# A change to a kernel

A Trainium2 kernel in raw Bass. Each change is traced through the code before it is run; then its result is given, and at the end why.

## The inputs

From the reference program:

~~~python
kernel_name = 'mk_lm_tower_d1_tok_ids1024_r4_ac8eb6'
~~~

The reference program's inputs, by name, type and shape:

~~~text
x: int32 [2, 2048]
L0_tok_emb: float32 [8000, 256]
L0_tok_wq: float32 [256, 256]
L0_tok_bq: float32 [256]
L0_tok_wk: float32 [256, 256]
L0_tok_bk: float32 [256]
L0_tok_wv: float32 [256, 256]
L0_tok_bv: float32 [256]
L0_tok_wo: float32 [256, 256]
L0_tok_bo: float32 [256]
L0_attn_f_in_w: float32 [1024, 256]
L0_attn_f_conv_w: float32 [512, 4]
L0_attn_f_conv_b: float32 [512]
L0_attn_f_xproj_w: float32 [48, 512]
L0_attn_f_dt_w: float32 [512, 16]
L0_attn_f_dt_b: float32 [512]
L0_attn_f_A_log: float32 [512, 16]
L0_attn_f_D: float32 [512]
L0_attn_f_out_w: float32 [256, 512]
L0_attn_b_in_w: float32 [1024, 256]
L0_attn_b_conv_w: float32 [512, 4]
L0_attn_b_conv_b: float32 [512]
L0_attn_b_xproj_w: float32 [48, 512]
L0_attn_b_dt_w: float32 [512, 16]
L0_attn_b_dt_b: float32 [512]
L0_attn_b_A_log: float32 [512, 16]
L0_attn_b_D: float32 [512]
L0_attn_b_out_w: float32 [256, 512]
L0_ffn_U1: float32 [256, 64]
L0_ffn_V1: float32 [64, 1024]
L0_ffn_b1: float32 [1024]
L0_ffn_U2: float32 [1024, 64]
L0_ffn_V2: float32 [64, 256]
L0_ffn_b2: float32 [256]
~~~

## The kernel

This version passes the check below. Parts that the changes do not touch are left out, as marked.

~~~python
import concourse.bass as bass
from concourse import mybir
from contextlib import ExitStack, contextmanager
import numpy as np
FP32 = mybir.dt.float32
BF16 = mybir.dt.bfloat16
I32 = mybir.dt.int32
U32 = mybir.dt.uint32
ALU = mybir.AluOpType
ACT = mybir.ActivationFunctionType
AX = mybir.AxisListType
P = 128
B, S, D = 2, 2048, 256
T = B * S
VOCAB = 8000
H, DK = 16, 16
HG = 4
G = B * H // HG
PARTS = 3
# ... lines 20 to 23 left out
CH = 512
NC = S // CH
NT = S // P
KD = D // P
VW = 32
LN_EPS = 1e-5
DI, DS, DC, R = 512, 16, 4, 16
ND = DI // P
# ... lines 32 to 37 left out
def semaphores(nc):
    taken = []
    def sem(name, start=ONE):
        taken.append(nc.alloc_semaphore(name=name))
        if start:
            nc.sync.sem_inc(taken[-1], start)
        return taken[-1]
    yield sem
    nc.clear_and_free_semaphores(taken)
# ... lines 47 to 52 left out
def embed_and_project(nc, sem, x, emb, weights, biases, q_scr, k_scr, v_all):
    with ExitStack() as ctx:
        def sb(name, shape, dt):
            return ctx.enter_context(nc.sbuf_tensor(name, shape, dt))
        def pb(name, shape, dt):
            return ctx.enter_context(nc.psum_tensor(name, shape, dt))
        ident = sb("p_ident", [P, P], FP32)
# ... lines 60 to 71 left out
        parts = [sb(f"p_parts{n}", [P, 2, PARTS, KD, CH], BF16) for n in "qk"]
# ... lines 73 to 76 left out
        w_in = sem("w_in")
# ... lines 78 to 94 left out
        with nc.Block() as block:
            @block.sync
            def _(sp):
                sp.dma_start(ids_i[:, :], x.rearrange("b (n p) -> (b n) p", p=P)).then_inc(ids_in, 16)
                for w, src in zip(w_sb, weights):
                    sp.dma_start(w[:, :, :], src.rearrange("(k p) n -> p k n", p=P)).then_inc(w_in, 16)
                for bc, src in zip(b_col, biases):
                    sp.dma_start(bc[:, :], src.rearrange("(k p) -> p k", p=P),
                                 allow_slow_non_contiguous=True).then_inc(w_in, 16)
                sp.dma_start(bv_row[:, :], biases[2].partition_broadcast(P)).then_inc(w_in, 16)
                for b, c, n, buf in chunks(sp):
                    for a, scr in enumerate((q_scr, k_scr)):
                        sp.wait_ge(parts_ok[a], ONE + n + 1)
                        for i in range(PARTS):
                            dst = scr[i, bass.ds(b, 1), :, bass.ds(c * CH, CH)].rearrange("b (k p) s -> p (b k) s", p=P)
                            sp.dma_start(dst, parts[a][:, buf, i]).then_inc(stored[a][buf], 16)
# ... lines 111 to 127 left out
            def _(pe):
                pe.wait_ge(ident_ok, ONE + 1)
                pe.wait_ge(ids_step, ONE + 4)
                nc.tensor.transpose(ps_t[:, 0, 0:NI], ids_f[:, 3], ident[0:NI, 0:NI]).then_inc(ids_col, 1)
                pe.wait_ge(ids_ok, ONE + 1)
                pe.wait_ge(w_in, ONE + 96)
# ... lines 134 to 160 left out
            def _(act):
                act.wait_ge(w_in, ONE + 96)
                for b, c, n, buf in chunks(act):
                    act.wait_ge(ht_ps, ONE + n + 1)
                    nc.scalar.activation(hT[:, buf], ps_t[:, :, :], ACT.Copy).then_inc(ht_ok, 1)
                    for a in range(2):
                        act.wait_ge(mm_done[a], ONE + n + 1)
                        act.wait_ge(parts_ok[a], ONE + n)
                        for m in range(KD):
                            nc.scalar.activation(full[a][:, m], ps_qk[a][:, m], ACT.Identity,
                                                 bias=b_col[a][:, m:m + 1]).then_inc(full_ok[a], 1)
            @block.vector
            def _(dve):
# ... lines 174 to 176 left out
                nc.vector.tensor_scalar(ids_f[:, 1], ids_f[:, 0], 0.0, float(VOCAB), ALU.is_lt, ALU.mult).then_inc(ids_step, 1)
                dve.wait_ge(ids_step, ONE + 2)
                nc.vector.tensor_tensor(ids_f[:, 2], ids_f[:, 0], ids_f[:, 1], ALU.add).then_inc(ids_step, 1)
# ... lines 180 to 183 left out
                dve.wait_ge(w_in, ONE + 96)
                for b, c, n, buf in chunks(dve):
                    for a in range(2):
                        dve.wait_ge(full_ok[a], ONE + KD * n + KD)
                        dve.wait_ge(stored[a][buf], ONE + (n - buf) * 8 * PARTS)
                        part = [parts[a][:, buf, i] for i in range(PARTS)]
                        done = (n * 2 + a) * 3
                        nc.vector.tensor_copy(part[0], full[a][:, :, :]).then_inc(step, 1)
                        dve.wait_ge(step, ONE + done + 1)
                        nc.vector.tensor_tensor(rest[:, :, :], full[a][:, :, :], part[0], ALU.subtract).then_inc(step, 1)
                        dve.wait_ge(step, ONE + done + 2)
                        nc.vector.tensor_copy(part[1], rest[:, :, :]).then_inc(step, 1)
                        dve.wait_ge(step, ONE + done + 3)
                        nc.vector.tensor_tensor(part[2], rest[:, :, :], part[1], ALU.subtract).then_inc(parts_ok[a], 1)
                        dve.wait_ge(parts_ok[a], ONE + n + 1)
                    dve.wait_ge(v_mm, ONE + n + 1)
                    for g in range(H // HG):
                        cols = slice(g * HG * DK, (g + 1) * HG * DK)
# ... lines 202 to 206 left out
def weight_transposes(nc, sem, sb, ident, banks, dirs, win_scr, xp_scr, dtw_scr, ow_scr):
    win = sb("w_in", [P, 2, 2 * DI // P, D], FP32)
# ... lines 209 to 218 left out
    for z in range(2):
# ... lines 220 to 223 left out
        for k in range(ND):
            cols = slice(k * P, (k + 1) * P)
# ... lines 226 to 231 left out
    def load(eng):
        for z, w in enumerate(dirs):
            eng.dma_start(win[:, z], w["in_w"].rearrange("(m p) k -> p m k", p=P)).then_inc(loaded, 16)
# ... lines 235 to 239 left out
    def transpose(pe, i):
        src, rows, cols, _ = blocks[i]
# ... lines 242 to 245 left out
        nc.tensor.transpose(banks[i % len(banks)][0:cols, 0:rows], src, ident[0:rows, 0:rows]).then_inc(transposed, 1)
    def copy(act, i):
        _, rows, cols, dsts = blocks[i]
# ... lines 249 to 254 left out
    def store(eng):
        eng.wait_ge(copied, ONE + len(blocks))
        for z in range(2):
            eng.dma_start(win_scr[z].rearrange("(k p) m -> p k m", p=P), win_t[:, z]).then_inc(stored, 16)
# ... lines 259 to 262 left out
def attention(nc, sem, q_scr, k_scr, v_all, o_scr, weights):
    with ExitStack() as ctx:
        def sb(name, shape, dt):
            return ctx.enter_context(nc.sbuf_tensor(name, shape, dt))
# ... lines 267 to 273 left out
        ident = sb("a_ident", [P, P], BF16)
# ... lines 275 to 308 left out
        def bank(i):
# ... lines 310 to 323 left out
        with nc.Block() as block:
# ... lines 325 to 373 left out
            def _(pool):
# ... lines 375 to 380 left out
                nc.gpsimd.tensor_copy(ident32[:, :], ident[:, :]).then_inc(ident32_ok, 1)
# ... lines 382 to 413 left out
            def _(pe):
# ... lines 415 to 431 left out
                def transpose_neg(m, read):
# ... lines 433 to 435 left out
                    nc.tensor.transpose(ps_n, neg_parts[:, :, :].rearrange("p a m -> p (a m)"),
                                        ident[:, :]).then_inc(neg_ps, 1)
# ... lines 438 to 442 left out
                def chunk(g, buf, c, v_buf, m_buf, m_c, with_neg):
                    e = g * NC + c
                    pe.wait_ge(neg_in, ONE + 16 * PARTS * (e + 1))
                    taken = 0
# ... lines 447 to 452 left out
                    for t in range(NT):
                        maximum()
                        for half in range(2):
                            pe.wait_ge(exped, ONE + e * NT * 2 + t * 2 + half + 1)
# ... lines 457 to 506 left out
            def _(act):
                def copy_neg(m):
                    act.wait_ge(neg_ps, ONE + m + 1)
                    act.wait_ge(neg_in, ONE + 16 * PARTS * m)
                    nc.scalar.activation(neg_rows[:, :], ps_n, ACT.Copy).then_inc(neg_t, 1)
                def copy_out(e):
                    act.wait_ge(pv_done, ONE + NT * e)
                    act.wait_ge(o_stored, ONE + 16 * HG * (e - 1))
                    nc.scalar.activation(o_sb[:, :], ps_o[:, :], ACT.Copy).then_inc(o_copied, 1)
                def chunk(g, c, first, with_neg):
                    e = g * NC + c
                    for t in range(NT):
                        if t >= 1 or not first:
                            act.wait_ge(pv_done, ONE + e * NT + t - 1)
                        for half in range(2):
                            if with_neg and t == 3 and half == 1:
                                copy_neg(e + 1)
                            act.wait_ge(scored, ONE + e * NT * 2 + t * 2 + half + 1)
# ... lines 525 to 544 left out
            def _(dve):
                def maxima(m):
                    for i in range(BLK):
# ... lines 548 to 550 left out
                        nc.vector.reduce_max(mx[:, i // NC, i % NC:i % NC + 1], bank(i), AX.X).then_inc(m_maxed, 1)
# ... lines 552 to 563 left out
        last = nc.vector.bn_stats(stats[:, t], h[:, t])
# ... lines 565 to 568 left out
        last = nc.vector.bn_aggr(mv[:, t], stats[:, t])
# ... lines 570 to 574 left out
        last = nc.vector.tensor_scalar(xn[:, t], h[:, t], mv[:, t, 0:1], rstd[:, t:t + 1], ALU.subtract, ALU.mult)
# ... lines 576 to 592 left out
def attention_out(nc, sem, o_scr, inv_scr, wo, bo, h_scr, xn_scr):
    with ExitStack() as ctx:
        def sb(name, shape, dt):
            return ctx.enter_context(nc.sbuf_tensor(name, shape, dt))
        def pb(name, shape, dt):
            return ctx.enter_context(nc.psum_tensor(name, shape, dt))
        ident = sb("o_ident", [P, P], FP32)
        w = sb("o_w", [P, KD, D], FP32)
        bias = sb("o_bias", [P, D], FP32)
# ... lines 602 to 614 left out
        w_in, cleared, ident_ok = sem("o_w_in"), sem("o_cleared"), sem("o_ident_ok")
# ... lines 616 to 622 left out
        with nc.Block() as block:
            @block.sync
            def _(sp):
                sp.dma_start(w[:, :, :], wo.rearrange("(k p) n -> p k n", p=P)).then_inc(w_in, 16)
                sp.dma_start(bias[:, :], bo.partition_broadcast(P)).then_inc(w_in, 16)
# ... lines 628 to 646 left out
            def _(pe):
                pe.wait_ge(w_in, ONE + 32)
                pe.wait_ge(ident_ok, ONE + 1)
                def transposes(n, buf):
                    pe.wait_ge(xn_ok, ONE + n + 1)
                    pe.wait_ge(t_ok, ONE + n - buf)
                    for t in range(4):
                        for k in range(KD):
                            last = nc.tensor.transpose(ps_t[:, buf, k, t * P:(t + 1) * P], xn[:, buf, t, k * P:(k + 1) * P],
                                                       ident[:, :])
# ... lines 657 to 667 left out
            def _(act):
# ... lines 669 to 676 left out
                for b, c, n, buf in batch_chunks(act):
                    act.wait_ge(mv_ok, ONE + n + 1)
                    nc.scalar.activation(std[:, :], mv[:, :, 1], ACT.Sqrt, bias=eps[:, :]).then_inc(std_ok, 1)
                    act.wait_ge(t_ps, ONE + n + 1)
                    act.wait_ge(x_stored[buf], ONE + (n - buf) * 8)
                    nc.scalar.activation(xt[:, buf], ps_t[:, buf], ACT.Copy).then_inc(t_ok, 1)
# ... lines 683 to 690 left out
            def _(dve):
                def scale(n, buf):
                    dve.wait_ge(in_ok[buf], ONE + (n - buf) * 32 + 64)
                    dve.wait_ge(h_ps, ONE + n - buf)
                    nc.vector.tensor_tensor(o_n[:, buf], o_in[:, buf], inv[:, buf], ALU.mult).then_inc(on_ok, 1)
                def norm(n, buf):
                    dve.wait_ge(h_ps, ONE + n + 1)
                    dve.wait_ge(h_stored[buf], ONE + (n - buf) * 8)
                    nc.vector.tensor_tensor(h[:, buf], ps_h[:, buf], bias[:, None, :].to_broadcast([P, 4, D]),
                                            ALU.add).then_inc(h_ok, 1)
                    dve.wait_ge(h_ok, ONE + n + 1)
                    dve.wait_ge(t_ps, ONE + n - buf)
                    normalize(nc, dve, h[:, buf], stats, mv, std[:, :], rstd[:, :], xn[:, buf], (step, mv_ok, std_ok, xn_ok), n)
                dve.wait_ge(sums_in, ONE + 16 * NC)
                nc.vector.reciprocal(sums[:, :], sums[:, :]).then_inc(inv_ok, 1)
                dve.wait_ge(w_in, ONE + 32)
                in_steps(dve, scale, norm)
NX = 2
# ... lines 709 to 715 stand in the diff
def mamba(nc, sem, dirs, win_scr, xp_scr, dtw_scr, xn_scr, y_scr, c_scr):
    with ExitStack() as ctx:
        def sb(name, shape, dt):
            return ctx.enter_context(nc.sbuf_tensor("m_" + name, shape, dt))
        def pb(name, shape, dt):
            return ctx.enter_context(nc.psum_tensor("m_" + name, shape, dt))
        def s_(name):
            return sem("m_" + name, 0)
        STEPS = 2 * B * NC
        LAST = STEPS * TILES
        def where(s):
            z, b, p = s // (B * NC), s // NC % B, s % NC
            return z, b, p, (NC - 1 - p if z else p)
        ident = sb("ident", [P, P], FP32)
        win = sb("win", [P, KD, 2 * DI], FP32)
        wxp = sb("wxp", [P, 2, ND, XPW], FP32)
        wdt = sb("wdt", [XPW, 2, DI], FP32)
# ... lines 733 to 743 stand in the diff
        proj = sb("proj", [XPW, 2, CH], FP32)
        bt = sb("bt", [P, 2, NTB, DS], FP32)
        delta = sb("delta", [P, 2, ND, CH], FP32)
        du = sb("du", [P, ND, CH], FP32)
        dut = sb("dut", [P, 2, NTB, DI], FP32)
        cb = sb("cb", [P, 2, CQ, CH], FP32)
        bu = sb("bu", [P, NBU, NTB, DI], FP32)
        da = sb("da", [P, NDA, CH], FP32)
        hs = sb("hs", [P, NHS, CH], FP32)
        g = sb("g", [P, NG, CH], FP32)
        carry = sb("carry", [P, DS, ND], FP32)
        ps_y = pb("ps_y", [P, ND, CH], FP32)
# ... lines 756 to 762 stand in the diff
        capped, e_ok, ln_ok, halo_ok = s_("capped"), s_("e_ok"), s_("ln_ok"), s_("halo_ok")
        c_out, c_in = s_("c_out"), [s_("c_in0"), s_("c_in1")]
# ... lines 765 to 778 stand in the diff
                eng.wait_ge(conved, u * ND + j - CONV + 1)
            elif DELTA <= j < Z:
# ... lines 781 to 805 stand in the diff
                def load_xn(s):
                    z, b, p, c = where(s)
                    if s >= 2:
# ... lines 809 to 820 stand in the diff
                def load_c(s, h):
                    n = s * (DS // CQ) + h
                    if n >= 2:
                        sp.wait_ge(g_ok, (n - 1) * CQ * ND)
                    if h == 0:
                        sp.wait_ge(c_out, 16 * (s + 1))
                    sp.dma_start(cb[:, n % 2], c_scr[s % 2, h * CQ:(h + 1) * CQ].partition_broadcast(P)).then_inc(c_in[n % 2], 16)
                def store_y(s):
                    z, b, p, c = where(s)
# ... lines 830 to 836 stand in the diff
                        sp.dma_start(cols[:, z, i], w[name].rearrange("(k p) -> p k", p=P),
                                     allow_slow_non_contiguous=True).then_inc(w_in, 16)
                    sp.dma_start(a_cur[:, z], w["A_log"].rearrange("(k p) n -> p k n", p=P)).then_inc(w_in, 16)
                    sp.dma_start(wxp[:, z], xp_scr[z]).then_inc(w_in, 16)
                    for first in (X_DT, X_DT2):
                        sp.dma_start(wdt[first:first + R, z], dtw_scr[z]).then_inc(w_in, 16)
                load_xn(1)
                store_c(0)
                load_c(0, 0)
                for s in range(STEPS):
# ... lines 847 to 852 stand in the diff
                            store_c(s + 1)
# ... lines 854 to 860 stand in the diff
                sp.wait_ge(stored, 16 * STEPS)
# ... lines 862 to 867 stand in the diff
                    if s:
                        pool.wait_ge(filled, number[s - 1, DUT + NTB - 1] + 1)
                    for dt in range(ND):
                        last = nc.gpsimd.tensor_tensor(du[:, dt], delta[:, s % 2, dt], xc[:, s % 2, dt], ALU.mult)
                    last.then_inc(du_ok, 1)
                make_du(0)
                for t in range(LAST):
                    s, k = divmod(t, TILES)
                    n = k // ND
                    quarter = s * (DS // CQ) + n // CQ
                    if k % (CQ * ND) == 0:
                        pool.wait_ge(c_in[quarter % 2], 16 * (quarter // 2 + 1))
                    if t >= NG:
# ... lines 881 to 886 stand in the diff
            def _(pe):
                def fill(s, j, part):
                    z, b, p, c = where(s if s < STEPS else 0)
                    q, f = s % 2, number[s, j]
                    bank = ps_a[:, f % NA]
                    first, final = part == 0, part == parts[j] - 1
                    if f >= NA and first:
                        evacuated(pe, f - NA)
# ... lines 895 to 904 stand in the diff
                        if dt == 0:
                            pe.wait_ge(y_ok, (s - 1) * ND)
                        for tb in range(NTB):
                            last = nc.tensor.transpose(bank[:, tb * P:(tb + 1) * P], zs[:, q, tb, dt * P:(dt + 1) * P], ident[:, :])
# ... lines 909 to 925 stand in the diff
                        last = nc.tensor.matmul(bank[0:XPW], wxp[:, z, part], xc[:, q, part], start=first, stop=final)
                    elif j == BT:
                        pe.wait_ge(taken, takes[s, PROJ])
                        for tb in range(NTB):
                            last = nc.tensor.transpose(bank[:, tb * DS:(tb + 1) * DS], proj[X_B:X_B + DS, q, tb * P:(tb + 1) * P],
                                                       ident[X_B:X_B + DS, X_B:X_B + DS])
                    elif j < Z:
                        dt = j - DELTA
                        rows = slice(X_DT2, X_DT2 + R) if dt % 2 else slice(X_DT, X_DT + R)
                        last = nc.tensor.matmul(bank, wdt[rows, z, dt * P:(dt + 1) * P], proj[rows, q], start=True, stop=True)
                    else:
                        tb = j - DUT
                        if tb == 0:
                            pe.wait_ge(du_ok, s + 1)
                        for dt in range(ND):
                            last = nc.tensor.transpose(bank[:, dt * P:(dt + 1) * P], du[:, dt, tb * P:(tb + 1) * P], ident[:, :])
                    if final:
                        last.then_inc(filled, 1)
# ... lines 944 to 950 stand in the diff
                        last = nc.tensor.transpose(ps_x[:, t % NX, tb * P:(tb + 1) * P],
                                                   bu[:, (s * DS + n) % NBU, tb, i * P:(i + 1) * P], ident[:, :])
                    last.then_inc(bu_ps, 1)
                def add(t):
                    s, k = divmod(t, TILES)
                    n, i = divmod(k, ND)
                    if n == 0 and s:
                        pe.wait_ge(y_ok, (s - 1) * ND + i + 1)
                    pe.wait_ge(g_ok, t + 1)
                    for tb in range(NTB):
                        last = nc.tensor.matmul(ps_y[:, i, tb * P:(tb + 1) * P], g[:, t % NG, tb * P:(tb + 1) * P], ident[:, :],
# ... lines 962 to 988 stand in the diff
            def _(act):
                def take(s, j):
# ... lines 991 to 1006 stand in the diff
                        nc.scalar.activation(ysb[:, j - YT], bank, ACT.Copy).then_inc(taken, 1)
                    elif j == PROJ:
                        if s >= 2:
                            act.wait_ge(c_out, 16 * (s - 1))
                        nc.scalar.activation(proj[:, q], bank[0:XPW], ACT.Copy).then_inc(taken, 1)
                    elif j == BT:
                        nc.scalar.activation(bt[:, q].rearrange("p t n -> p (t n)"), bank[:, 0:NTB * DS], ACT.Copy).then_inc(taken, 1)
                    elif j < DUT:
                        nc.scalar.activation(zs[:, q, j - Z], bank, ACT.Copy).then_inc(taken, 1)
                    else:
# ... lines 1017 to 1023 stand in the diff
                def softplus(s, half):
                    dts = slice(half * 2, half * 2 + 2)
                    act.wait_ge(capped, s * ND + half * 2 + 2)
                    nc.scalar.activation(delta[:, s % 2, dts], delta[:, s % 2, dts], ACT.Exp).then_inc(e_ok, 1)
                    act.wait_ge(e_ok, s * 2 + half + 1)
                    nc.scalar.activation(delta[:, s % 2, dts], delta[:, s % 2, dts], ACT.Ln, bias=1.0).then_inc(ln_ok, 1)
                def stage_a(s, j):
                    if j == SILU:
                        if s < STEPS:
                            silu_x(s)
                        if s:
                            silu_z(s - 1)
                        nc.scalar.preload_act_table_set("natural_log_exp_and_others")
                    elif j >= SOFTPLUS:
                        if s < STEPS:
                            softplus(s, j - SOFTPLUS)
                    elif (s, j) in number:
                        take(s, j)
                act.wait_ge(w_in, 16 * 16)
# ... lines 1043 to 1054 stand in the diff
                act.wait_ge(a_ok, 1)
                for tb in range(NTB):
                    turn(0, tb)
                for t in range(LAST):
                    s, k = divmod(t, TILES)
                    n, i = divmod(k, ND)
                    z, q = where(s)[0], s % 2
                    if k == 0:
                        act.wait_ge(delta_ok, (s + 1) * ND)
                    if s * DS + n + 1 < STEPS * DS:
                        turn(s * DS + n + 1, i)
# ... lines 1066 to 1073 stand in the diff
            def _(dve):
                def take_conv(s, j):
                    z, b, p, c = where(s)
                    q, f = s % 2, number[s, j]
# ... lines 1078 to 1085 stand in the diff
                        dve.wait_ge(du_ok, s - 1)
                    dve.wait_ge(filled, f + 1)
                    nc.vector.tensor_scalar(delta[:, q, dt], ps_a[:, f % NA], cols[:, where(s)[0], 1, dt:dt + 1], CAP, ALU.add, ALU.min
                                            ).then_inc(capped, 1)
                def join(s, dt):
                    q, f = s % 2, number[s, DELTA + dt]
                    dve.wait_ge(ln_ok, s * 2 + dt // 2 + 1)
                    nc.vector.scalar_tensor_tensor(out=delta[:, q, dt], in0=ps_a[:, f % NA], scalar=cols[:, where(s)[0], 1, dt:dt + 1],
                                                   in1=delta[:, q, dt], op0=ALU.add, op1=ALU.max).then_inc(delta_ok, 1)
                def stage_a(s, j):
                    if j >= JOIN:
                        join(s, j - JOIN)
                    elif j >= DELTA:
                        cap(s, j - DELTA)
                    else:
                        take_conv(s, j)
                def gate(s, i):
                    dve.wait_ge(z_ok, s + 1)
                    dve.wait_ge(summed, s * TILES + (DS - 1) * ND + i + 1)
                    gated = zs[:, s % 2, :, i * P:(i + 1) * P]
                    nc.vector.tensor_tensor(gated, ps_y[:, i].rearrange("p (t d) -> p t d", d=P), gated, ALU.mult).then_inc(y_ok, 1)
                dve.wait_ge(w_in, 16 * 16)
# ... lines 1108 to 1121 stand in the diff
                    n, i = divmod(k, ND)
                    rev = slice(None, None, -1) if z else slice(None)
                    end = 0 if z else CH - 1
                    if t >= NHS:
                        dve.wait_ge(g_ok, t - NHS + 1)
                    if p and i == 0:
                        dve.wait_ge(carry_ok, (s // NC * (NC - 1) + p - 1) * DS + n + 1)
                    dve.wait_ge(da_ok, t + 1)
                    dve.wait_ge(bu_ps, t + 1)
                    nc.vector.tensor_tensor_scan(hs[:, t % NHS, rev], da[:, t % NDA, rev], ps_x[:, t % NX, rev],
                                                 carry[:, n, i:i + 1] if p else 0.0, ALU.mult, ALU.add).then_inc(h_ok, 1)
                    if i == ND - 1 and p < NC - 1:
                        first = t % NHS - (ND - 1)
                        dve.wait_ge(h_ok, t + 1)
# ... lines 1136 to 1143 stand in the diff
    NF = FF // P
    NY = 2 * DI // P
    NCH = T // CH
    with ExitStack() as ctx:
        def sb(name, shape, dt):
            return ctx.enter_context(nc.sbuf_tensor("ffn_" + name, shape, dt))
        def pb(name, shape, dt):
            return ctx.enter_context(nc.psum_tensor("ffn_" + name, shape, dt))
        ident = sb("ident", [P, P], FP32)
# ... lines 1153 to 1175 left out
        def s_(name, start=ONE):
            return sem("ffn_" + name, start)
        w_in, cleared, ident_ok, eps_ok = s_("w_in"), s_("cleared"), s_("ident_ok"), s_("eps_ok")
        wo_in = s_("wo_in")
        y_in = [s_("y_in0"), s_("y_in1")]
        h_ps, h_ok = s_("h_ps"), s_("h_ok")
        step, mv_ok, std_ok, xn_ok = s_("step"), s_("mv_ok"), s_("std_ok"), s_("xn_ok")
        t_ps, t_ok, p_ps, p_ok = s_("t_ps"), s_("t_ok"), s_("p_ps"), s_("p_ok")
        g_ps, g_ok, q_ps, q_ok, o_ps = s_("g_ps"), s_("g_ok"), s_("q_ps"), s_("q_ok"), s_("o_ps")
        hb_ok, res_ok = s_("hb_ok"), s_("res_ok")
        stored = [s_("stored0"), s_("stored1")]
# ... lines 1187 to 1192 left out
        with nc.Block() as block:
# ... lines 1194 to 1210 left out
            def _(pe):
# ... lines 1212 to 1226 left out
                def body(n, buf, last_chunk):
# ... lines 1228 to 1236 left out
                    def down(k):
                        pe.wait_ge(g_ok, ONE + n * NF + k + 3)
                        return nc.tensor.matmul(ps_pq[:, :], wu2[:, k], hid[:, buf, k], start=k == 0, stop=k == NF - 1)
                    for m in range(NF):
                        pe.wait_ge(g_ok, ONE + n * NF + m + 1)
# ... lines 1242 to 1256 left out
                pe.wait_ge(w_in, ONE + 6 * 16)
# ... lines 1258 to 1261 left out
            def _(act):
                def root(n):
                    act.wait_ge(mv_ok, ONE + n + 1)
                    nc.scalar.activation(std[:, :], mv[:, :, 1], ACT.Sqrt, bias=eps[:, :]).then_inc(std_ok, 1)
                def copy_t(n):
                    act.wait_ge(t_ps, ONE + n + 1)
                    nc.scalar.activation(xt[:, :, :], ps_t[:, :, :], ACT.Copy).then_inc(t_ok, 1)
                def body(n, buf, last_chunk):
                    act.wait_ge(p_ps, ONE + n + 1)
                    nc.scalar.activation(pt[:, :], ps_pq[:, :], ACT.Copy).then_inc(p_ok, 1)
                    for m in range(NF):
# ... lines 1273 to 1275 left out
                        nc.scalar.activation(hid[:, buf, m], ps_g[m % 2][:, :], ACT.Gelu_apprx_tanh,
                                             bias=bias1[:, m:m + 1]).then_inc(g_ok, 1)
                    act.wait_ge(q_ps, ONE + n + 1)
                    nc.scalar.activation(qt[:, :], ps_pq[:, :], ACT.Copy).then_inc(q_ok, 1)
# ... lines 1280 to 1284 left out
                act.dma_start(bias2[:, :], b2.partition_broadcast(P)).then_inc(w_in, 16)
                act.dma_start(wu1[:, :, :], u1.rearrange("(k p) r -> p k r", p=P)).then_inc(w_in, 16)
                act.dma_start(bias1[:, :], b1.rearrange("(k p) -> p k", p=P), allow_slow_non_contiguous=True).then_inc(w_in, 16)
                act.dma_start(wv1[:, :], v1).then_inc(w_in, 16)
                act.dma_start(wu2[:, :, :], u2.rearrange("(k p) r -> p k r", p=P)).then_inc(w_in, 16)
                act.dma_start(wv2[:, :], v2).then_inc(w_in, 16)
                act.wait_ge(eps_ok, ONE + 1)
                act.wait_ge(w_in, ONE + 6 * 16)
                act.sem_inc(g_ok, 2)
# ... lines 1294 to 1299 left out
            def _(dve):
                def norm(n, buf):
                    dve.wait_ge(h_ps, ONE + n + 1)
                    dve.wait_ge(y_in[buf], ONE + (n - buf) * 24 + 48)
                    nc.vector.tensor_tensor(h[:, buf], ps_h[:, :, :], h[:, buf], ALU.add).then_inc(h_ok, 1)
# ... lines 1305 to 1307 left out
                    nc.vector.tensor_tensor(res[:, buf], h[:, buf], bias2[:, None, :].to_broadcast([P, 4, D]),
                                            ALU.add).then_inc(hb_ok, 1)
                def finish(n, buf):
                    dve.wait_ge(hb_ok, ONE + n + 1)
                    dve.wait_ge(o_ps, ONE + n + 1)
                    nc.vector.tensor_tensor(res[:, buf], ps_h[:, :, :], res[:, buf], ALU.add).then_inc(res_ok, 1)
# ... lines 1314 to 1317 left out
                dve.wait_ge(w_in, ONE + 6 * 16)
                norm(0, 0)
                chunks(dve, body)
def lm_tower(nc, a, out):
# ... lines 1322 to 1330 left out
    win_scr = scratch("win_scr", [2, D, 2 * DI], FP32)
# ... lines 1332 to 1337 left out
    with nc.sbuf_tensor("v_all", [P, B, H // HG, NT, HG * DK], FP32) as v_all:
# ... lines 1339 to 1341 left out
        with semaphores(nc) as sem:
            attention(nc, sem, q_scr, k_scr, v_all, o_scr, (dirs, win_scr, xp_scr, dtw_scr, ow_scr))
    with semaphores(nc) as sem:
        attention_out(nc, sem, o_scr, inv_scr, a["L0_tok_wo"], a["L0_tok_bo"], h_scr, xn_scr)
    with semaphores(nc) as sem:
        mamba(nc, sem, dirs, win_scr, xp_scr, dtw_scr, xn_scr, y_scr, c_scr)
# ... lines 1348 to 1364 left out
~~~

## The check

Each version is built for the chip and then run in the instruction-level simulator with its race detector on. The run must end, and the outputs must be finite and agree with the reference within bounds. A version can fail by a data race, a semaphore race, a deadlock, NaN or inf, wrong values, a read of memory that it has not written, or a refusal by the build. The simulator fills memory that was never written with NaN and refuses most reads of bytes that still belong to an earlier tile.

## Change 1, to the kernel above

~~~diff
--- before.py
+++ after.py
@@ -709,7 +709,8 @@
 NA = 2
 TILES = ND * DS
 NTB = CH // P
-NDA, NHS, NG, NBU = 5, 8, 4, 3
+NDA, NHS, NG, NBU = 7, 8, 5, 3
+HB = DC - 1
 LAG = 4
 CQ = 2
 CAP = 20.0
@@ -733,11 +734,10 @@
         conv_w = sb("conv_w", [P, 2, ND, DC], FP32)
         cols = sb("cols", [P, 2, 3, ND], FP32)
         a_cur = sb("a_cur", [P, 2, ND, DS], FP32)
-        taps = sb("taps", [P, 2, ND, DC, P], FP32)
-        skips = sb("skips", [P, 2, ND, P], FP32)
+        taps = sb("taps", [P, 2, ND, DC - 1, P], FP32)
         xn = sb("xn", [P, 2, KD, CH], FP32)
-        xh = sb("xh", [P, ND, CH], FP32)
-        halo = sb("halo", [P, ND, DC - 1], FP32)
+        xh = sb("xh", [P, ND, HB + CH + HB], FP32)
+        nothing = sb("nothing", [P, ND, HB], FP32)
         xc = sb("xc", [P, 2, ND, CH], FP32)
         zs = sb("zs", [P, 2, NTB, DI], FP32)
         ysb = sb("ysb", [P, ND, CH], FP32)
@@ -756,7 +756,7 @@
         ps_x = pb("ps_x", [P, NX, CH], FP32)
         ps_a = pb("ps_a", [P, NA, CH], FP32)
         cleared, ident_ok = sem("m_cleared"), sem("m_ident_ok")
-        w_in, win_in, xn_in = s_("w_in"), s_("win_in"), [s_("xn_in0"), s_("xn_in1")]
+        w_in, win_x, win_z, xn_in = s_("w_in"), s_("win_x"), s_("win_z"), [s_("xn_in0"), s_("xn_in1")]
         taps_ok, a_exp, a_ok = s_("taps_ok"), s_("a_exp"), s_("a_ok")
         filled, taken, conved = s_("filled"), s_("taken"), s_("conved")
         z_ok, x_ok, delta_ok, du_ok = s_("z_ok"), s_("x_ok"), s_("delta_ok"), s_("du_ok")
@@ -765,14 +765,41 @@
         bt_ok, da_ok, bu_ps, h_ok, carry_ok = s_("bt_ok"), s_("da_ok"), s_("bu_ps"), s_("h_ok"), s_("carry_ok")
         g_ok, summed, y_ok = s_("g_ok"), s_("summed"), s_("y_ok")
         stored = s_("stored")
+        bt_dve, half_ok, zero_ok = s_("bt_dve"), s_("half_ok"), s_("zero_ok")
         XH, CONV, YT, PROJ, BT, DELTA, Z, DUT = 0, 4, 8, 12, 13, 14, 18, 22
         FILLS = 26
-        sequence = [*range(XH, YT), *range(PROJ, Z), *range(YT, PROJ), Z, *range(DUT, DUT + NTB), *range(Z + 1, DUT)]
-        order = [(u, j) for u in range(STEPS + 2) for j in sequence
-                 if (2 <= u if YT <= j < PROJ else u < STEPS)]
+        PE_AT = {XH: (-8, -7), XH + 1: (-6, -5), XH + 2: (-3, -2), XH + 3: (0, 1),
+                 CONV: (4, 5, 6), CONV + 1: (8, 9, 10), CONV + 2: (12, 13, 14), CONV + 3: (16, 17, 18),
+                 YT: (20,), YT + 1: (21,), YT + 2: (24,), YT + 3: (25,), PROJ: (26, 27, 28, 29),
+                 Z: (30, 31), BT: (32,), DELTA: (35,), DELTA + 1: (35,), DELTA + 2: (40,), DELTA + 3: (40,),
+                 Z + 1: (46, 47), Z + 2: (48, 49), Z + 3: (50, 51),
+                 DUT: (52,), DUT + 1: (53,), DUT + 2: (54,), DUT + 3: (55,)}
+        SILU, SOFTPLUS = FILLS, FILLS + 2
+        ACT_AT = {XH: -3, XH + 1: -1, XH + 2: 2, XH + 3: 5, SILU: 24, YT: 25, YT + 1: 26, YT + 2: 28, YT + 3: 29,
+                  PROJ: 33, Z: 35, BT: 36, SOFTPLUS: 39, SOFTPLUS + 1: 45,
+                  Z + 1: 51, Z + 2: 53, Z + 3: 55, DUT: 56, DUT + 1: 57, DUT + 2: 58, DUT + 3: 59}
+        JOIN = FILLS
+        DVE_AT = {CONV: 6, CONV + 1: 10, CONV + 2: 14, CONV + 3: 18,
+                  DELTA: 35, DELTA + 1: 36, JOIN: 38, JOIN + 1: 39,
+                  DELTA + 2: 40, DELTA + 3: 41, JOIN + 2: 43, JOIN + 3: 44}
+        DU_AT = 44
+        GATE_AT = 2
+        SKIP_AT = (2, 5, 8, 13)
+        parts = {j: len(PE_AT[j]) for j in PE_AT}
+        def exists(u, j):
+            return 2 <= u if YT <= j < PROJ else u < STEPS
+        order = sorted(((u, j) for u in range(STEPS + 2) for j in PE_AT if exists(u, j)),
+                       key=lambda x: (x[0] * TILES + PE_AT[x[1]][0], x[1]))
         by_act = [(u, j) for u, j in order if not (CONV <= j < YT or DELTA <= j < Z)]
         number = {x: f for f, x in enumerate(order)}
         takes = {x: f + 1 for f, x in enumerate(by_act)}
+        def due(at, slot):
+            found = [(u, j) for j, k in at.items() for u in range(STEPS + 2) if (u - 1) * TILES + k == slot]
+            return sorted(found, key=lambda x: x[1])
+        def by_dve(m):
+            return m % 2 == 1
+        def scaled_by_act(m):
+            return (m + 1) * NTB - (m + 1) // 2
         def evacuated(eng, f):
             u, j = order[f]
             if CONV <= j < YT:
@@ -781,25 +808,6 @@
                 eng.wait_ge(delta_ok, u * ND + j - DELTA + 1)
             else:
                 eng.wait_ge(taken, takes[u, j])
-        parts = {j: KD if j < CONV or Z <= j < DUT else DC if j < YT else ND if j == PROJ else 1 for j in sequence}
-        PE_FROM = {0: XH, 2: XH + 1, 4: XH + 2, 6: XH + 3,
-                   8: CONV, 12: CONV + 1, 16: CONV + 2, 20: CONV + 3,
-                   28: PROJ, 33: BT, 34: DELTA, 40: DELTA + 2,
-                   44: YT, 45: YT + 1, 46: YT + 2, 47: YT + 3, 48: Z,
-                   50: DUT, 51: DUT + 1, 52: DUT + 2, 53: DUT + 3, 54: Z + 1, 56: Z + 2, 58: Z + 3}
-        PE_AT = {k + part: (j, part) for k, j in PE_FROM.items() for part in range(parts[j])}
-        SKIP_AT = 5
-        SILU, SOFTPLUS = FILLS, FILLS + 1
-        ACT_AT = {5: XH, 7: XH + 1, 9: XH + 2, 11: XH + 3,
-                  27: SILU, 35: PROJ, 37: BT, 39: SOFTPLUS, 45: SOFTPLUS + 1,
-                  48: YT, 49: YT + 1, 50: YT + 2, 51: YT + 3, 53: Z,
-                  54: DUT, 55: DUT + 1, 56: DUT + 2, 57: DUT + 3, 59: Z + 1, 61: Z + 2, 63: Z + 3}
-        JOIN = FILLS
-        DVE_AT = {11: CONV, 15: CONV + 1, 19: CONV + 2, 23: CONV + 3,
-                  34: DELTA, 35: DELTA + 1, 37: JOIN, 38: JOIN + 1,
-                  40: DELTA + 2, 41: DELTA + 3, 43: JOIN + 2, 44: JOIN + 3}
-        DU_AT = 44
-        GATE_AT = 2
         with nc.Block() as block:
             @block.sync
             def _(sp):
@@ -809,12 +817,14 @@
                         sp.wait_ge(filled, number[s - 2, Z + NTB - 1] + 1)
                     sp.dma_start(xn[:, s % 2], xn_scr[b, :, c * CH:(c + 1) * CH].rearrange("(k p) s -> p k s", p=P)
                                  ).then_inc(xn_in[s % 2], 16)
-                def load_win(z):
+                def load_win_x(z):
+                    if z:
+                        sp.wait_ge(filled, number[STEPS // 2 - 1, XH + ND - 1] + 1)
+                    sp.dma_start(win[:, :, 0:DI], win_scr[z][:, 0:DI].rearrange("(k p) m -> p k m", p=P)).then_inc(win_x, 16)
+                def load_win_z(z):
                     if z:
                         sp.wait_ge(filled, number[STEPS // 2 - 1, Z + NTB - 1] + 1)
-                    for half in range(2):
-                        sp.dma_start(win[:, :, half * DI:(half + 1) * DI],
-                                     win_scr[z][:, half * DI:(half + 1) * DI].rearrange("(k p) m -> p k m", p=P)).then_inc(win_in, 16)
+                    sp.dma_start(win[:, :, DI:2 * DI], win_scr[z][:, DI:2 * DI].rearrange("(k p) m -> p k m", p=P)).then_inc(win_z, 16)
                 def store_c(s):
                     sp.wait_ge(taken, takes[s, PROJ])
                     sp.dma_start(c_scr[s % 2], proj[X_C:X_C + DS, s % 2]).then_inc(c_out, 16)
@@ -830,7 +840,8 @@
                     sp.wait_ge(taken, takes[s + 2, YT + ND - 1])
                     sp.dma_start(y_scr[z][b, :, c * CH:(c + 1) * CH].rearrange("(k p) s -> p k s", p=P), ysb[:, :]).then_inc(stored, 16)
                 load_xn(0)
-                load_win(0)
+                load_win_x(0)
+                load_win_z(0)
                 for z, w in enumerate(dirs):
                     sp.dma_start(conv_w[:, z], w["conv_w"].rearrange("(k p) c -> p k c", p=P)).then_inc(w_in, 16)
                     for i, name in enumerate(("conv_b", "dt_b", "D")):
@@ -847,6 +858,8 @@
                     load_c(s, 1)
                     if s + 2 < STEPS:
                         load_xn(s + 2)
+                    if s == STEPS // 2 - 2:
+                        load_win_x(1)
                     for h in range(2, DS // CQ):
                         load_c(s, h)
                         if h == 6 and s + 1 < STEPS:
@@ -854,7 +867,7 @@
                     if s > 0:
                         store_y(s - 1)
                     if s == STEPS // 2 - 2:
-                        load_win(1)
+                        load_win_z(1)
                     if s + 1 < STEPS:
                         load_c(s + 1, 0)
                 store_y(STEPS - 1)
@@ -862,6 +875,9 @@
             @block.gpsimd
             def _(pool):
                 identity(nc.gpsimd, ident[:, :], cleared, ident_ok)
+                nc.gpsimd.memset(nothing[:, :, :], 0.0).then_inc(zero_ok, 1)
+                pool.wait_ge(w_in, 16 * 16)
+                skips = 0
                 def make_du(s):
                     pool.wait_ge(delta_ok, (s + 1) * ND)
                     pool.wait_ge(x_ok, s + 1)
@@ -880,7 +896,15 @@
                     if t >= NG:
                         pool.wait_ge(summed, t - NG + 1)
                     pool.wait_ge(h_ok, t + 1)
-                    nc.gpsimd.tensor_tensor(g[:, t % NG], hs[:, t % NHS], cb[:, quarter % 2, n % CQ], ALU.mult).then_inc(g_ok, 1)
+                    i = k % ND
+                    if n == SKIP_AT[i]:
+                        skips += 1
+                        nc.gpsimd.tensor_tensor(g[:, t % NG], hs[:, t % NHS], cb[:, quarter % 2, n % CQ], ALU.mult).then_inc(half_ok, 1)
+                        pool.wait_ge(half_ok, skips)
+                        nc.gpsimd.scalar_tensor_tensor(out=g[:, t % NG], in0=xc[:, s % 2, i], scalar=cols[:, where(s)[0], 2, i:i + 1],
+                                                       in1=g[:, t % NG], op0=ALU.mult, op1=ALU.add).then_inc(g_ok, 1)
+                    else:
+                        nc.gpsimd.tensor_tensor(g[:, t % NG], hs[:, t % NHS], cb[:, quarter % 2, n % CQ], ALU.mult).then_inc(g_ok, 1)
                     if k == DU_AT and s + 1 < STEPS:
                         make_du(s + 1)
             @block.tensor
@@ -895,10 +919,12 @@
                     if j < CONV:
                         if j == XH and first:
                             pe.wait_ge(xn_in[q], 16 * (s // 2 + 1))
-                            pe.wait_ge(win_in, 16 * 2 * (z + 1))
+                            pe.wait_ge(win_x, 16 * (z + 1))
                         last = nc.tensor.matmul(bank, win[:, part, j * P:(j + 1) * P], xn[:, q, part], start=first, stop=final)
                     elif Z <= j < DUT:
                         tb = j - Z
+                        if first:
+                            pe.wait_ge(win_z, 16 * (z + 1))
                         last = nc.tensor.matmul(bank, xn[:, q, part, tb * P:(tb + 1) * P], win[:, part, DI:2 * DI], start=first, stop=final)
                     elif YT <= j < PROJ:
                         dt = j - YT
@@ -909,17 +935,11 @@
                     elif j < YT:
                         dt = j - CONV
                         if dt == 0 and first:
-                            pe.wait_ge(taps_ok, 2 * z + 1)
+                            pe.wait_ge(taps_ok, z + 1)
                             pe.wait_ge(taken, takes[s, XH + ND - 1])
-                        back = part
-                        here, there = (slice(0, CH - back), slice(back, CH)) if z else (slice(back, CH), slice(0, CH - back))
-                        last = nc.tensor.matmul(bank[:, here], taps[:, z, dt, DC - 1 - back], xh[:, dt, there],
-                                                start=first, stop=final and p == 0)
-                        for tap in range(DC - 1 if p and final else 0):
-                            back = DC - 1 - tap
-                            here, there = (slice(CH - back, CH), slice(0, back)) if z else (slice(0, back), slice(DC - 1 - back, DC - 1))
-                            last = nc.tensor.matmul(bank[:, here], taps[:, z, dt, tap], halo[:, dt, there],
-                                                    start=False, stop=tap == DC - 2)
+                        back = part + 1
+                        start = HB + back if z else HB - back
+                        last = nc.tensor.matmul(bank, taps[:, z, dt, DC - 1 - back], xh[:, dt, start:start + CH], start=first, stop=final)
                     elif j == PROJ:
                         if first:
                             pe.wait_ge(x_ok, s + 1)
@@ -944,7 +964,8 @@
                 def inject(t):
                     s, k = divmod(t, TILES)
                     n, i = divmod(k, ND)
-                    pe.wait_ge(bt_ok, (s * DS + n + 1) * NTB)
+                    pe.wait_ge(bt_ok, scaled_by_act(s * DS + n))
+                    pe.wait_ge(bt_dve, (s * DS + n + 1) // 2)
                     if t >= NX:
                         pe.wait_ge(h_ok, t - NX + 1)
                     for tb in range(NTB):
@@ -962,27 +983,23 @@
                                                 is_transpose=True, start=n == 0 and tb == 0,
                                                 stop=n == DS - 1 and tb == NTB - 1)
                     last.then_inc(summed, 1)
-                    if n == SKIP_AT:
-                        for tb in range(NTB):
-                            nc.tensor.matmul(ps_y[:, i, tb * P:(tb + 1) * P], xc[:, s % 2, i, tb * P:(tb + 1) * P], skips[:, where(s)[0], i],
-                                             start=False, stop=False)
                 pe.wait_ge(w_in, 16 * 16)
                 pe.wait_ge(ident_ok, ONE + 1)
                 pe.wait_ge(taps_ok, 2)
-                for j in sequence:
-                    if (0, j) in number:
-                        for part in range(parts[j]):
-                            fill(0, j, part)
+                for u, j in order:
+                    for part in range(parts[j]):
+                        if (u - 1) * TILES + PE_AT[j][part] < 0:
+                            fill(u, j, part)
                 for t in range(LAST + LAG):
-                    s, k = divmod(t, TILES)
                     if t < LAST:
                         inject(t)
                     if t >= LAG:
                         add(t - LAG)
-                    if t < LAST and k in PE_AT and (s + 1, PE_AT[k][0]) in number:
-                        fill(s + 1, *PE_AT[k])
-                        if PE_AT[k][0] in (DELTA, DELTA + 2):
-                            fill(s + 1, PE_AT[k][0] + 1, 0)
+                    if t < LAST:
+                        for part in range(DC):
+                            for u, j in due({j: k[part] for j, k in PE_AT.items() if part < len(k)}, t):
+                                if (u, j) in number:
+                                    fill(u, j, part)
                 for j in range(YT, PROJ):
                     fill(STEPS + 1, j, 0)
             @block.scalar
@@ -991,16 +1008,19 @@
                     z, b, p, c = where(s if s < STEPS else 0)
                     q, f = s % 2, number[s, j]
                     bank = ps_a[:, f % NA]
-                    if j == XH and s:
-                        act.wait_ge(filled, number[s - 1, CONV + ND - 1] + 1)
-                        if p:
+                    if j == XH:
+                        if s:
+                            act.wait_ge(filled, number[s - 1, CONV + ND - 1] + 1)
+                            act.wait_ge(conved, s * ND)
                             act.wait_ge(taken, takes[s - 1, XH + ND - 1])
-                            nc.scalar.activation(halo[:, :, :], xh[:, :, 0:DC - 1] if z else xh[:, :, CH - (DC - 1):CH], ACT.Copy
-                                                 ).then_inc(halo_ok, 1)
-                            act.wait_ge(halo_ok, s // NC * (NC - 1) + p)
+                        else:
+                            act.wait_ge(zero_ok, 1)
+                        kept = nothing[:, :, :] if p == 0 else xh[:, :, HB:2 * HB] if z else xh[:, :, CH:CH + HB]
+                        nc.scalar.activation(xh[:, :, HB + CH:] if z else xh[:, :, 0:HB], kept, ACT.Copy).then_inc(halo_ok, 1)
+                        act.wait_ge(halo_ok, s + 1)
                     act.wait_ge(filled, f + 1)
                     if j < CONV:
-                        nc.scalar.activation(xh[:, j], bank, ACT.Copy).then_inc(taken, 1)
+                        nc.scalar.activation(xh[:, j, HB:HB + CH], bank, ACT.Copy).then_inc(taken, 1)
                     elif j < PROJ:
                         if j == YT and s > 2:
                             act.wait_ge(stored, 16 * (s - 2))
@@ -1017,7 +1037,9 @@
                         nc.scalar.activation(dut[:, q, j - DUT], bank, ACT.Copy).then_inc(taken, 1)
                 def silu_x(s):
                     act.wait_ge(conved, (s + 1) * ND)
-                    nc.scalar.activation(xc[:, s % 2], xc[:, s % 2], ACT.Silu).then_inc(x_ok, 1)
+                    for dt in range(ND):
+                        last = nc.scalar.activation(xc[:, s % 2, dt], xc[:, s % 2, dt], ACT.Silu, bias=cols[:, where(s)[0], 0, dt:dt + 1])
+                    last.then_inc(x_ok, 1)
                 def silu_z(s):
                     act.wait_ge(taken, takes[s, Z + NTB - 1])
                     nc.scalar.activation(zs[:, s % 2], zs[:, s % 2], ACT.Silu).then_inc(z_ok, 1)
@@ -1043,12 +1065,15 @@
                 nc.scalar.activation(a_cur[:, :], a_cur[:, :], ACT.Exp).then_inc(a_exp, 1)
                 act.wait_ge(a_exp, 1)
                 nc.scalar.activation(a_cur[:, :], a_cur[:, :], ACT.Copy, scale=-1.0).then_inc(a_ok, 1)
-                for k in sorted(ACT_AT):
-                    stage_a(0, ACT_AT[k])
+                for slot in range(-TILES, 0):
+                    for u, j in due(ACT_AT, slot):
+                        stage_a(u, j)
                 def turn(m, tb):
                     s, n = divmod(m, DS)
                     if n == 0:
                         act.wait_ge(taken, takes[s, DUT + tb])
+                    if by_dve(m) and tb == NTB - 1:
+                        return
                     if m >= NBU:
                         act.wait_ge(bu_ps, (m - NBU + 1) * ND)
                     nc.scalar.activation(bu[:, m % NBU, tb], dut[:, s % 2, tb], ACT.Copy, scale=bt[:, s % 2, tb, n:n + 1]).then_inc(bt_ok, 1)
@@ -1066,8 +1091,8 @@
                     if t >= NDA:
                         act.wait_ge(h_ok, t - NDA + 1)
                     nc.scalar.activation(da[:, t % NDA], delta[:, q, i], ACT.Exp, scale=a_cur[:, z, i, n:n + 1]).then_inc(da_ok, 1)
-                    if k in ACT_AT:
-                        stage_a(s + 1, ACT_AT[k])
+                    for u, j in due(ACT_AT, t):
+                        stage_a(u, j)
                 for j in range(YT, PROJ):
                     take(STEPS + 1, j)
             @block.vector
@@ -1078,8 +1103,9 @@
                     if s >= 2 and j == CONV:
                         dve.wait_ge(summed, (s - 1) * TILES)
                     dve.wait_ge(filled, f + 1)
-                    nc.vector.tensor_scalar(xc[:, q, j - CONV], ps_a[:, f % NA], cols[:, z, 0, j - CONV:j - CONV + 1], None, ALU.add
-                                            ).then_inc(conved, 1)
+                    dt = j - CONV
+                    nc.vector.scalar_tensor_tensor(out=xc[:, q, dt], in0=xh[:, dt, HB:HB + CH], scalar=conv_w[:, z, dt, DC - 1:DC],
+                                                   in1=ps_a[:, f % NA], op0=ALU.mult, op1=ALU.add).then_inc(conved, 1)
                 def cap(s, dt):
                     q, f = s % 2, number[s, DELTA + dt]
                     if s >= 2 and dt == 0:
@@ -1108,14 +1134,19 @@
                 dve.wait_ge(ident_ok, ONE + 1)
                 for z in range(2):
                     for dt in range(ND):
-                        for tap in range(DC):
+                        for tap in range(DC - 1):
                             last = nc.vector.tensor_scalar(taps[:, z, dt, tap], ident[:, :], conv_w[:, z, dt, tap:tap + 1], None, ALU.mult)
                     last.then_inc(taps_ok, 1)
-                    for dt in range(ND):
-                        last = nc.vector.tensor_scalar(skips[:, z, dt], ident[:, :], cols[:, z, 2, dt:dt + 1], None, ALU.mult)
-                    last.then_inc(taps_ok, 1)
-                for k in sorted(DVE_AT):
-                    stage_a(0, DVE_AT[k])
+                def turn(m):
+                    s, n = divmod(m, DS)
+                    dve.wait_ge(taken, takes[s, DUT + NTB - 1])
+                    if m >= NBU:
+                        dve.wait_ge(bu_ps, (m - NBU + 1) * ND)
+                    nc.vector.tensor_scalar(bu[:, m % NBU, NTB - 1], dut[:, s % 2, NTB - 1], bt[:, s % 2, NTB - 1, n:n + 1], None, ALU.mult
+                                            ).then_inc(bt_dve, 1)
+                for slot in range(-TILES, 0):
+                    for u, j in due(DVE_AT, slot):
+                        stage_a(u, j)
                 for t in range(LAST):
                     s, k = divmod(t, TILES)
                     z, b, p, c = where(s)
@@ -1136,8 +1167,11 @@
                         nc.vector.reduce_max(carry[:, n, :], hs[:, first:first + ND, end:end + 1], AX.X).then_inc(carry_ok, 1)
                     if s and k in range(GATE_AT, GATE_AT + ND):
                         gate(s - 1, k - GATE_AT)
-                    if s + 1 < STEPS and k in DVE_AT:
-                        stage_a(s + 1, DVE_AT[k])
+                    for u, j in due(DVE_AT, t):
+                        if u < STEPS:
+                            stage_a(u, j)
+                    if i == 1 and by_dve(s * DS + n + 1) and s * DS + n + 1 < STEPS * DS:
+                        turn(s * DS + n + 1)
                 for i in range(ND):
                     gate(STEPS - 1, i)
 def mamba_out_and_ffn(nc, sem, y_scr, ow_scr, h_scr, u1, v1, b1, u2, v2, b2, out):
~~~

### Trace

1. Hunks in order.
- Constants: `NDA` 5 to 7, `NG` 4 to 5, new `HB = 3`.
- Buffers: `taps` loses one tap, `skips` and `halo` go, `xh` gets two borders of 3, `nothing` is new.
- Semaphores: `win_in` splits into `win_x` and `win_z`; `bt_dve`, `half_ok`, `zero_ok` are new.
- Schedule: `PE_AT`, `ACT_AT`, `DVE_AT` become tables keyed by fill, some with negative slots; `order` is sorted; `due` looks up a slot.
- SP: the `win` load is split into `load_win_x` and `load_win_z`.
- Pool: zeroes `nothing`, waits for `w_in`, adds the D skip into `g`.
- PE: the conv reads bordered `xh` with three taps, `inject` waits for both `bt_ok` and `bt_dve`, the skip matmuls go, and the prologue and loop use the new tables.
- ACT: border copy in `take`, biased Silu, prologue over `range(-TILES, 0)`, `turn` skips one block on odd m.
- DVE: the conv adds the last tap, `taps_ok` is incremented once per z, a new `turn`, and the same prologue range.

2. Space. `taps` falls by 4096 bytes per partition, `skips` by 4096. `da` grows by 4096, `g` by 2048, `xh` by 96, and `nothing` equals the old `halo` at 48. The net is 1952 bytes less, so it fits if the old one did.

3. Conv arithmetic. For z=0, back=1..3, `start = HB - back` gives xh[t+3-back], which is x[t-back]; the tap is `DC - 1 - back`. The last read ends at column 513, inside the written 0..514. For z=1 the start is 3+back, with the highest end at 518 = 3+512+3. The border for z=0 is `CH:CH + HB` = 512..514, the last three data columns; for z=1 it is 3..5, the first three. The missing tap 3 comes from DVE with `conv_w[:, z, dt, DC - 1:DC]`, and the bias comes in Silu through `cols[..., 0, ...]`. The values agree.

4. Are the old `xh` bytes safe from the border copy? ACT waits for `filled` of the last conv and for `conved, s * ND`, covering both PE and DVE readers. The later data copies follow `halo_ok, s + 1`. With one increment per s the count matches, provided `take(s, XH)` runs for every s, including s=0. That proviso needs step 8.

5. Pool skip. The first `g` write increments `half_ok`, and `pool.wait_ge(half_ok, skips)` precedes the second, which reads `g` and increments `g_ok` once. So `g_ok` still counts t+1. `xc` is covered by `make_du`'s `x_ok` wait, `cols` by `w_in`, and its overwrite by DVE's `summed, (s - 1) * TILES`. All operands are in SBUF, as the PSUM rule for this engine demands. The Trainium skill does not say whether Pool takes a scalar_tensor_tensor, so a small doubt about the build remains.

6. `bu` split. For m=0, `scaled_by_act(0)` = 4 and `bt_dve` needs 0. For m=1 these are 8-1=7 and 1, where ACT does 4+3 and DVE one. For m=255 they are 1024-128=896 and 128. The counts match. `taps_ok` reaches 2, meeting both `pe.wait_ge(taps_ok, 2)` and z+1.

7. PE schedule. TILES = ND*DS = 4*16 = 64. In `order`, the keys for u=0 begin at -8: (0,XH), (0,XH+1), (0,XH+2), (0,XH+3), then (0,CONV). Thus `number` is 0,1,2,3,4 and `takes` for the four XH fills is 1,2,3,4. The PE prologue walks `order` with the test `(u - 1) * TILES + PE_AT[j][part] < 0`. (0,XH) is at -72 and -71, which passes. So PE does issue every fill of u=0, and for u=1 those of XH..XH+2 at -8..-2. The loop then starts with (1,XH+3) at 0. The final u=17 YT fills are explicit. No fill is lost on PE.

8. Does ACT's prologue also cover all of u=0? It runs `for slot in range(-TILES, 0)`, i.e. -64..-1, over `due(ACT_AT, slot)`, which matches `(u - 1) * TILES + k == slot`. With `ACT_AT` XH: -3, (0,XH) falls at -67. With XH+1: -1, (0,XH+1) falls at -65. Both are below -64 and are never visited. XH+2 at 2 gives -62, XH+3 at 5 gives -59. For u=1, XH at -3 and XH+1 at -1 are visited. The main loop begins at t=0, so it cannot recover -67 or -65. The closing loop after it only takes YT of u=17. The ACT lines between `act.wait_ge(w_in, 16 * 16)` and `def turn` are all in the diff, and none calls `take(0, XH)`.

9. Following that to the machine. ACT's first `take` is (0,XH+2): j is not XH, so it goes to `act.wait_ge(filled, f + 1)` with f=2, i.e. filled >= 3. `taken` is still 0.
PE fills f=0 into bank 0 (filled 1) and f=1 into bank 1 (filled 2). At f=2, `f >= NA and first` holds with NA=2, so `evacuated(pe, 0)` runs. order[0] is (0,XH), neither conv nor delta, so PE executes `wait_ge(taken, takes[0, XH])`, i.e. taken >= 1.
PE waits for taken 1, ACT for filled 3. `taken` is incremented only in ACT's `take`, and `filled` only by PE in `fill`. Neither can move, on any schedule.

10. Can another engine break this? DVE's smallest value is CONV: 6, slot -58, inside the range. Its first act there waits for filled 5. Pool waits in `make_du(0)` for `delta_ok`, and SP waits for `taken` in `store_c(0)`. None increments `taken` or `filled`. All five streams stop.

11. Remaining places. The `win` halves: `load_win_x(1)` waits for step 7's XH+3 fill and PE waits `win_x, 16 * (z + 1)`; the z half is handled likewise with Z+3. SP issues x(1) at s=6 after `load_c(6,1)`, while the XH fill of step 7 is issued around t=320+56..384, so it does not depend on later loads. This closes.

12. Weighing. The conv, skip and count changes hold. The certain fault is the negative slots for u=0 falling outside `range(-TILES, 0)` on ACT, so the two first evacuations are dropped. It is met at mamba's third fill, before any values are compared. The only rival is a build refusal of the Pool instruction, which nothing printed supports. The forecast is a deadlock between PE (taken >= 1) and ACT (filled >= 3).

Verdict before the run: it deadlocks (chance of passing: 3 in 100).

### Result

The version was refused by the build.

~~~text
ValueError: I-10610: Engine Pool is invalid for TensorScalarPtr instruction. Must be DVE. A scalar_tensor_tensor runs only on the Vector engine (DVE), and the compiler refuses the program. Use nc.vector.scalar_tensor_tensor
  line 1396, in kernel: lm_tower(nc, args, out)
  line 1381, in lm_tower: mamba(nc, sem, dirs, win_scr, xp_scr, dtw_scr, xn_scr, y_scr, c_scr)
  line 875, in mamba: @block.gpsimd
  line 904, in _: nc.gpsimd.scalar_tensor_tensor(out=g[:, t % NG], in0=xc[:, s % 2, i], scalar=cols[:, where(s)[0], 2, i:i + 1],
~~~

## Trying a fix

The build refuses the new D skip at line 904: `nc.gpsimd.scalar_tensor_tensor` becomes a TensorScalarPtr instruction, which only DVE takes. Nothing had run yet. A repair must form `hs * cb + D * xc` on Pool with accepted instructions and no new buffer. Pool already uses `tensor_tensor`. After PROJ and `make_du(s)`, only the skip still reads `xc[:, s % 2, i]`, so it can be scaled in place with `cols` broadcast, then added to `g`. Moving the instruction to DVE would split the `g_ok` count between engines. The other `scalar_tensor_tensor` calls printed are on DVE. Step 8's fault also stands: ACT's range starts at -64, while `take(0, XH)` and `take(0, XH + 1)` fall at -67 and -65. Its range must start lower.

~~~diff
--- before.py
+++ after.py
@@ -900,8 +900,10 @@
                     if n == SKIP_AT[i]:
                         skips += 1
+                        pool.wait_ge(du_ok, s + 1)
+                        nc.gpsimd.tensor_tensor(xc[:, s % 2, i], xc[:, s % 2, i],
+                                                cols[:, where(s)[0], 2, i:i + 1].to_broadcast([P, CH]), ALU.mult).then_inc(half_ok, 1)
                         nc.gpsimd.tensor_tensor(g[:, t % NG], hs[:, t % NHS], cb[:, quarter % 2, n % CQ], ALU.mult).then_inc(half_ok, 1)
-                        pool.wait_ge(half_ok, skips)
-                        nc.gpsimd.scalar_tensor_tensor(out=g[:, t % NG], in0=xc[:, s % 2, i], scalar=cols[:, where(s)[0], 2, i:i + 1],
-                                                       in1=g[:, t % NG], op0=ALU.mult, op1=ALU.add).then_inc(g_ok, 1)
+                        pool.wait_ge(half_ok, 2 * skips)
+                        nc.gpsimd.tensor_tensor(g[:, t % NG], g[:, t % NG], xc[:, s % 2, i], ALU.add).then_inc(g_ok, 1)
                     else:
                         nc.gpsimd.tensor_tensor(g[:, t % NG], hs[:, t % NHS], cb[:, quarter % 2, n % CQ], ALU.mult).then_inc(g_ok, 1)
@@ -1066,5 +1068,5 @@
                 act.wait_ge(a_exp, 1)
                 nc.scalar.activation(a_cur[:, :], a_cur[:, :], ACT.Copy, scale=-1.0).then_inc(a_ok, 1)
-                for slot in range(-TILES, 0):
+                for slot in range(-2 * TILES, 0):
                     for u, j in due(ACT_AT, slot):
                         stage_a(u, j)
~~~

Pool now issues only `tensor_tensor`, and each skip adds two to `half_ok` and one to `g_ok`. The in-place write follows `du_ok`, and the next conv write to that `xc` half follows `summed`, so both sides are ordered without a new buffer. The wider range makes ACT take all of u=0 in `by_act` order. The remaining risks are the broadcast's shape, a reader of `xc` in a left-out line, and a slot order that the refusal hid. Chance of passing: 80 in 100.

The patched version passed the check.

The run confirms that the build accepts the patched version and that it ends with right values; it was not run on a chip. The patch cures the refusal, keeping the D skip on Pool but giving up the fused form for an extra `tensor_tensor` per skip and destroying `xc`. Neither the wider range nor `du_ok, s + 1` was tested alone. "Its range must start lower" is too strong: two explicit `take` calls before ACT's prologue loop would also serve. "A repair must form" the sum on Pool without a new buffer is also too strong: that was a choice, and the earlier version added the skip by matmuls on PE. "Pool now issues only `tensor_tensor`" is false of the whole Pool block, which also holds `identity` and the `memset` of `nothing`; it is true of the skip. The feared reader of `xc` in a left-out line cannot exist: `xc` belongs to `mamba`, whose lines all stand in the listing or the diff.

## Why change 1 failed

The rule comes from the message: on this target a scalar_tensor_tensor is legal on the Vector engine alone. Operands, waits and schedule play no part. Before the change PE added the skip term by matmuls of `xc` against `skips`, and Pool had no such instruction.

The second fault was never run. Its rule is that every fill PE issues must be evacuated before PE can reuse the bank: by DVE for the conv and delta fills, and by a `take` on ACT for all others, the XH fills among them. The old prologue, `for k in sorted(ACT_AT)`, walked the whole table and so missed none.

On a chip. The build refuses this version, so no program exists and nothing reaches a chip.

The trace in hindsight. Step 5 went wrong. It reached the exact instruction, left its legality as a small doubt and went on. Step 12 then called the build refusal a rival "which nothing printed supports" and ranked a deadlock first, although a refusal precedes every run. Legality on Pool was argued from SBUF placement alone. There were printed hints: the other printed scalar_tensor_tensor calls stand on `nc.vector`, as in `join` and the new `take_conv`, and Pool's other printed two-input arithmetic is `tensor_tensor`. They do not prove the rule, but they made the new call an unprecedented pair of engine and operation.

The second fault, from steps 8 and 9, holds on recount. No run showed that deadlock: the refusal hid it, and the patched version mended both places at once.

To carry over. When a change places an operation such as scalar_tensor_tensor on an engine where the kernel has not used it, check that this engine accepts that very instruction, apart from where its operands lie. Weigh that doubt before the run-time faults, since a refusal would come before any run.
